# A change to a kernel

A Trainium2 kernel in Tile for eight cores. Each change is traced through the code before it is run; then its result is given, and at the end why.

## The inputs

From the reference program:

~~~python
kernel_name = 'mk_xattn_ffn_d1_seqx_r2_35db0b'
~~~

The reference program's inputs, by name, type and shape, before any split over the cores:

~~~text
x: bfloat16 [8, 1024, 512]
ctx_1024: bfloat16 [8, 64, 512]
L0_xattn_ln_l_w: bfloat16 [512]
L0_xattn_ln_l_b: bfloat16 [512]
L0_xattn_ln_c_w: bfloat16 [512]
L0_xattn_ln_c_b: bfloat16 [512]
L0_xattn_Wq: bfloat16 [512, 1024]
L0_xattn_Wkv: bfloat16 [512, 2048]
L0_xattn_Wo: bfloat16 [1024, 512]
L0_xattn_bo: bfloat16 [512]
L0_ffn_clip_x: bfloat16 [1]
L0_ffn_clip_down: bfloat16 [1]
L0_ffn_w_gate: bfloat16 [1408, 512]
L0_ffn_w_up: bfloat16 [1408, 512]
L0_ffn_w_down: bfloat16 [512, 1408]
~~~

## The kernel

This version passes the check below.

~~~python
from concourse import bass, mybir
from concourse.libnrt import (
    PhysicalAddress,
    get_dma_mask_from_physical,
    logical_to_physical_core_id,
)
F32 = mybir.dt.float32
BF16 = mybir.dt.bfloat16
I16 = mybir.dt.int16
ALU = mybir.AluOpType
ACT = mybir.ActivationFunctionType
AX = mybir.AxisListType
ENG = mybir.EngineType
P = 128
TOK = 1024
NT = TOK // P
DIM = 512
KD = DIM // P
H = 16
D = 64
S = 64
INNER = H * D
FF = 1408
NI = FF // P
EPS = 1e-5
QMAX = 127.0
GROUPS = [list(range(8))]
PW = 4 * KD * P
PD = NI * 64
O_SC = PW + PD
O_SD = O_SC + 8
PAY = O_SD + 2 * 64
def input_shard_spec():
    ax = ("core_a", "core_b", "hbm")
    return {
        "x": (ax, None, None),
        "ctx_1024": (ax, None, None),
        "L0_ffn_w_down": (ax, None),
    }
class Region:
    def __init__(self, pool, at):
        self.pool, self.at = pool, at
    def tile(self, shape, dtype, name):
        n = mybir.dt.size(dtype)
        for d in shape[1:]:
            n *= d
        off = self.at
        self.at += -(-n // 32) * 32
        return self.pool.tile(shape, dtype, name=name, offset=off)
def kernel(tc, ins, outs):
    nc = tc.nc
    out = outs[0]
    x_d = ins["x"][0]
    ctx_d = ins["ctx_1024"][0]
    PSUM = bass.MemoryType.PSUM
    pid_sp = nc.sync.partition_id()
    with (
        tc.tile_pool(name="const", bufs=1) as cp,
        tc.tile_pool(name="small", bufs=2) as sp,
        tc.tile_pool(name="big", bufs=1) as big_pool,
    ):
        lnv = cp.tile([16, P], BF16, name="lnv")
        for n, key in enumerate(("ln_c_w", "ln_c_b", "ln_l_w", "ln_l_b")):
            (nc.sync if n == 0 else nc.scalar).dma_start(
                lnv[4 * n:4 * n + 4, :], ins["L0_xattn_" + key][:].rearrange("(k p) -> k p", p=P)
            )
        clips = cp.tile([1, 2], BF16, name="clips")
        nc.scalar.dma_start(clips[:, 0:1], ins["L0_ffn_clip_x"][:].unsqueeze(0))
        nc.scalar.dma_start(clips[:, 1:2], ins["L0_ffn_clip_down"][:].unsqueeze(0))
        ident = cp.tile([P, P], BF16, name="ident")
        nc.gpsimd.memset(ident[:], 0.0)
        nc.gpsimd.affine_select(
            out=ident[:], in_=ident[:], compare_op=ALU.not_equal, fill=1.0, base=0,
            pattern=[[-1, P]], channel_multiplier=1,
        )
        ones_row = cp.tile([1, P], F32, name="ones_row")
        nc.gpsimd.memset(ones_row[:], 1.0)
        frac = cp.tile([1, P], BF16, name="frac")
        nc.gpsimd.memset(frac[:], 0.5)
        nhalf = cp.tile([P, NT], F32, name="nhalf")
        nc.gpsimd.memset(nhalf[:], -0.5)
        identf = cp.tile([P, P], F32, name="identf")
        ones64 = cp.tile([64, P], F32, name="ones64")
        x2 = cp.tile([P, NT, DIM], F32, name="x2")
        am = cp.tile([P, NT], F32, name="am")
        wall = cp.tile([P, 8, PAY], BF16, name="wall")
        sig = cp.tile([1, 2], F32, name="sig")
        sgr = cp.tile([1, 2, P], F32, name="sgr")
        gx = cp.tile([1, 8], F32, name="gx")
        gh = cp.tile([1, 8], F32, name="gh")
        dummy = cp.tile([1, 2], F32, name="dummy")
        big = big_pool
        pa = Region(big, 16 * 1024)
        with (
            tc.tile_pool(name="wk", bufs=2) as wk,
            tc.tile_pool(name="psA", bufs=2, space=PSUM) as ps,
        ):
            def ps_sc(shape, dtype):
                return ps.tile(shape, dtype, name="sc", tag="sc", bufs=4)
            def ps_et(shape, dtype):
                return ps.tile(shape, dtype, name="et", tag="et", bufs=2)
            def ps_av(shape, dtype):
                return ps.tile(shape, dtype, name="av", tag="av", bufs=2)
            ctx = pa.tile([S, DIM], BF16, name="ctx")
            nc.sync.dma_start(ctx[:], ctx_d)
            x = pa.tile([P, NT, DIM], BF16, name="x")
            xr = x_d.rearrange("(p t) d -> p t d", p=P)
            nc.sync.dma_start(x[:, 0:2, :], xr[:, 0:2, :])
            nc.sync.dma_start(x[:, 2:4, :], xr[:, 2:4, :])
            wkv_d = ins["L0_xattn_Wkv"][:, :].rearrange("(k p) n -> p k n", p=P)
            wq_d = ins["L0_xattn_Wq"][:, :].rearrange("(k p) n -> p k n", p=P)
            wq = big_pool.tile([P, KD, INNER], BF16, name="wq", offset=0)
            wk_s = big_pool.tile([P, KD, INNER], BF16, name="wk_s", offset=8 * 1024)
            nc.sync.dma_start(wk_s[:], wkv_d[:, :, 0:INNER])
            nc.sync.dma_start(wq[:], wq_d)
            nc.sync.dma_start(x[:, 4:8, :], xr[:, 4:8, :])
            w4 = pa.tile([P, 4, DIM], BF16, name="w4")
            t1 = 8 + pid_sp * 3 // 8
            for n, key in enumerate(("L0_ffn_w_gate", "L0_ffn_w_up")):
                wd = ins[key]
                nc.sync.dma_start(w4[:, 2 * n, :], wd[bass.ds(pid_sp * P, P), :])
                nc.sync.dma_start(w4[:, 2 * n + 1, :], wd[bass.ds(t1 * P, P), :])
            wdn = pa.tile([64, FF], BF16, name="wdn")
            nc.sync.dma_start(wdn[:], ins["L0_ffn_w_down"][:, :])
            wv_s = pa.tile([P, KD, INNER], BF16, name="wv_s")
            nc.sync.dma_start(wv_s[:], wkv_d[:, :, INNER:2 * INNER])
            bo = pa.tile([1, DIM], BF16, name="bo")
            nc.sync.dma_start(bo[:], ins["L0_xattn_bo"][:].unsqueeze(0))
            wo = pa.tile([P, 8, DIM], BF16, name="wo")
            nc.sync.dma_start(wo[:], ins["L0_xattn_Wo"][:, :].rearrange("(k p) n -> p k n", p=P))
            warm = pa.tile([P, DIM], BF16, name="warm")
            nc.vector.memset(warm[:], 0.0)
            def keep_warm(n, ps_=None):
                pw = (ps_ or ps_av)([P, DIM], F32)
                for _ in range(n):
                    nc.tensor.matmul(pw[:], warm[:, 0:P], warm[:], start=True, stop=True)
            kb = pa.tile([P, 8, P], BF16, name="kb")
            vb = pa.tile([P, 8, P], BF16, name="vb")
            nc.gpsimd.memset(kb[:], 0.0)
            nc.gpsimd.tensor_copy(identf[:], ident[:])
            nc.gpsimd.memset(ones64[:], 1.0)
            nc.gpsimd.memset(vb[:], 0.0)
            latT = pa.tile([P, KD, TOK], BF16, name="latT")
            lat = pa.tile([P, NT, DIM], BF16, name="lat")
            mv = pa.tile([P, NT, 2], F32, name="mv")
            rs = pa.tile([P, NT], F32, name="rs")
            lnp = pa.tile([P, 16], F32, name="lnp")
            ctxT = pa.tile([P, KD, S], BF16, name="ctxT")
            wqT = pa.tile([P, 8, DIM], BF16, name="wqT")
            a_s = pa.tile([P, KD, S * H], BF16, name="a_s")
            b_s = pa.tile([P, 8, DIM], BF16, name="b_s")
            pay = pa.tile([P, PAY], BF16, name="pay")
            payf = pay[:].bitcast(F32)
            es, scs, eTs = {}, {}, {}
            stats, pavs = {}, {}
            sq = pa.tile([P, DIM], BF16, name="sq")
            nm = pa.tile([P, NT], F32, name="nm")
            ss = pa.tile([P, NT], F32, name="ss")
            nmr = pa.tile([P, NT], F32, name="nmr")
            RD = DIM ** -0.5
            def lat_stats(t0, n):
                for t in range(t0, t0 + n):
                    st = sp.tile([P, 6], F32, name="st_x")
                    nc.vector.bn_stats(st[:], x[:, t, :])
                    nc.vector.bn_aggr(mv[:, t, :], st[:])
                sl = slice(t0, t0 + n)
                nc.vector.tensor_scalar(rs[:, sl], mv[:, sl, 1], 1.0 + EPS, EPS * EPS, ALU.mult, ALU.add)
                nc.gpsimd.tensor_tensor(rs[:, sl], rs[:, sl], nhalf[:, sl], ALU.pow)
            def lat_sums(t0, n):
                for t in range(t0, t0 + n):
                    nc.scalar.activation(sq[:], x[:, t, :], ACT.Copy, accum_out=mv[:, t, 0:1])
                sl = slice(t0, t0 + n)
                nc.gpsimd.tensor_scalar(nm[:, sl], mv[:, sl, 0], -RD / DIM, None, ALU.mult)
                nc.gpsimd.tensor_scalar(mv[:, sl, 0], mv[:, sl, 0], 1.0 / DIM, None, ALU.mult)
            def lat_squares(t0, n):
                for t in range(t0, t0 + n):
                    nc.scalar.activation(
                        sq[:], x[:, t, :], ACT.Square, scale=RD, bias=nm[:, t:t + 1], accum_out=mv[:, t, 1:2]
                    )
                sl = slice(t0, t0 + n)
                nc.gpsimd.tensor_scalar(rs[:, sl], mv[:, sl, 1], 1.0 + EPS, EPS * EPS, ALU.mult, ALU.add)
                nc.gpsimd.tensor_tensor(rs[:, sl], rs[:, sl], nhalf[:, sl], ALU.pow)
            def lat_norm(t0, n, engine=nc.vector):
                for t in range(t0, t0 + n):
                    engine.tensor_scalar(
                        lat[:, t, :], x[:, t, :], mv[:, t, 0:1], rs[:, t:t + 1], ALU.subtract, ALU.mult
                    )
            def lat_trans(t0, n):
                per = 1024 // (n * P)
                for k0 in range(0, KD, per):
                    pt = ps_et([P, per, n * P], BF16)
                    for kk in range(per):
                        for tt in range(n):
                            nc.tensor.transpose(
                                pt[:, kk, tt * P:(tt + 1) * P], lat[:, t0 + tt, (k0 + kk) * P:(k0 + kk + 1) * P],
                                ident[:],
                            )
                    for kk in range(per):
                        k = k0 + kk
                        nc.scalar.activation(
                            latT[:, k, t0 * P:(t0 + n) * P], pt[:, kk, :], ACT.Identity,
                            scale=lnp[:, 8 + k:9 + k], bias=lnp[:, 12 + k:13 + k],
                        )
            def kv_blocks(dst, wsrc, scl):
                pk = ps_sc([P, 8, S], F32)
                for m in range(8):
                    for k in range(KD):
                        nc.tensor.matmul(
                            pk[:, m, :], wsrc[:, k, m * P:(m + 1) * P], ctxT[:, k, :],
                            start=(k == 0), stop=(k == KD - 1),
                        )
                d4 = dst[:].rearrange("p m (s b) -> p m s b", b=2)
                if dst is vb:
                    nc.scalar.mul(d4[0:64, :, :, 0], pk[0:64], scl)
                else:
                    nc.vector.tensor_scalar(d4[0:64, :, :, 0], pk[0:64], scl, None, ALU.mult)
                nc.scalar.mul(d4[64:128, :, :, 1], pk[64:128], scl)
            def make_v():
                kv_blocks(vb, wv_s, 1.0)
            def make_b():
                for m in range(8):
                    pq = (ps_av if m % 2 == 0 else ps_et)([P, DIM], F32)
                    nc.tensor.matmul(pq[:], vb[:, m, :], wo[:, m, :], start=True, stop=(m > 0))
                    if m == 0:
                        nc.tensor.matmul(pq[:], frac[:], bo[:], start=False, stop=True)
                    nc.scalar.copy(b_s[:, m, :], pq[:])
            def scores(g):
                t0, n = groups[g]
                scs[g] = []
                es[g] = wk.tile([P, 1, S * H], BF16, name="e", bufs=6)
                for j in range(n):
                    t = t0 + j
                    hfs = [ps_sc([P, 512], F32) for _ in range(2)]
                    scs[g].append(hfs)
                    for k in range(KD):
                        for hf in range(2):
                            nc.tensor.matmul(
                                hfs[hf][:], latT[:, k, t * P:(t + 1) * P],
                                a_s[:, k, 512 * hf:512 * hf + 512],
                                start=(k == 0), stop=(k == KD - 1),
                            )
            def copy_scores(g):
                nc.scalar.copy(es[g][:, 0, 0:512], scs[g][0][0][:])
            def clip_scores(g):
                yield lambda: nc.vector.tensor_scalar(
                    es[g][:, 0, 512:1024], scs[g][0][1][:], 11.0, -11.0, ALU.min, ALU.max
                )
            def views(g):
                q = 8 * groups[g][1]
                ef = es[g][:, 0:groups[g][1], :].rearrange("p g c -> p (g c)")
                return q, ef, ef.rearrange("p (m s b) -> p m s b", m=q, b=2)
            def sub_max(g):
                q, ef, e4 = views(g)
                mx_t = wk.tile([P, 8, 32, 2], BF16, name="mx")
                mx = mx_t[:, 0:q]
                tt = nc.vector.tensor_tensor
                yield lambda: nc.vector.tensor_scalar(
                    ef[:, 0:512], ef[:, 0:512], 11.0, -11.0, ALU.min, ALU.max
                )
                yield lambda: tt(mx, e4[:, :, 0:32, :], e4[:, :, 32:64, :], ALU.max)
                for w in (16, 8, 4, 2, 1):
                    yield lambda: tt(mx[:, :, 0:w, :], mx[:, :, 0:w, :], mx[:, :, w:2 * w, :], ALU.max)
                yield lambda: tt(e4, e4, mx[:, :, 0:1, :].to_broadcast([P, q, S, 2]), ALU.subtract)
            def exponent(g):
                q, ef, e4 = views(g)
                nc.scalar.activation(ef, ef, ACT.Exp)
            def normalize(g):
                q, ef, e4 = views(g)
                tt = nc.vector.tensor_tensor
                sm_t = wk.tile([P, 8, 32, 2], BF16, name="sm")
                sm = sm_t[:, 0:q]
                sf_t = wk.tile([P, 8, 8, 2], F32, name="sf")
                sf = sf_t[:, 0:q]
                ri = wk.tile([P, 8, 1, 2], F32, name="ri")
                rib = wk.tile([P, 8, 1, 2], BF16, name="rib")
                yield lambda: tt(sm, e4[:, :, 0:32, :], e4[:, :, 32:64, :], ALU.add)
                yield lambda: tt(sm[:, :, 0:16, :], sm[:, :, 0:16, :], sm[:, :, 16:32, :], ALU.add)
                yield lambda: tt(sf, sm[:, :, 0:8, :], sm[:, :, 8:16, :], ALU.add)
                for w in (4, 2, 1):
                    yield lambda: tt(sf[:, :, 0:w, :], sf[:, :, 0:w, :], sf[:, :, w:2 * w, :], ALU.add)
                yield lambda: nc.vector.reciprocal(ri[:, 0:q], sf[:, :, 0:1, :])
                yield lambda: nc.vector.tensor_copy(rib[:, 0:q], ri[:, 0:q])
                yield lambda: tt(e4, e4, rib[:, 0:q].to_broadcast([P, q, S, 2]), ALU.mult)
            def in_turn(*lists):
                lists = list(lists)
                while lists:
                    for li in list(lists):
                        op = next(li, None)
                        if op is None:
                            lists.remove(li)
                        else:
                            op()
            def flip(g):
                e = es.pop(g)
                pet = ps_et([P, 8, P], BF16)
                for m in range(8):
                    nc.tensor.transpose(pet[:, m, :], e[:, 0, m * P:(m + 1) * P], ident[:])
                eT = wk.tile([P, 8, P], BF16, name="eT", bufs=3)
                if g < NT - 1:
                    nc.scalar.copy(eT[:], pet[:])
                else:
                    nc.scalar.copy(eT[:, 0:4, :], pet[:, 0:4, :])
                    nc.vector.tensor_copy(eT[:, 4:8, :], pet[:, 4:8, :])
                    keep_warm(6, ps_sc)
                eTs[g] = [eT]
            def attend(g):
                t0, n = groups[g]
                for j in range(n):
                    t = t0 + j
                    pav = ps_av([P, DIM], F32)
                    nc.tensor.matmul(pav[:], ident[:], x[:, t, :], start=True, stop=False)
                    for m in range(8):
                        nc.tensor.matmul(pav[:], eTs[g][j][:, m, :], b_s[:, m, :], start=False, stop=(m == 7))
                    pavs[t] = pav
            def copy_x2(t):
                c = slice(t, t + 1)
                if t in BN:
                    st = sp.tile([P, 6], F32, name="st_2")
                    nc.vector.bn_stats(st[:], pavs[t][:])
                    nc.vector.bn_aggr(mv[:, t, :], st[:])
                    nc.scalar.copy(x2[:, t, :], pavs[t][:])
                    nc.vector.tensor_scalar(ss[:, c], mv[:, t, 1:2], EPS, None, ALU.add)
                    nc.gpsimd.tensor_tensor(ss[:, c], ss[:, c], nhalf[:, c], ALU.pow)
                else:
                    nc.scalar.activation(x2[:, t, :], pavs.pop(t)[:], ACT.Identity, accum_out=nm[:, c])
                    nc.gpsimd.tensor_scalar(nm[:, c], nm[:, c], -RD / DIM, None, ALU.mult)
            def ln_stats(t):
                c = slice(t, t + 1)
                nc.scalar.activation(
                    sq[:], x2[:, t, :], ACT.Square, scale=RD, bias=nm[:, c], accum_out=ss[:, c]
                )
                nc.gpsimd.tensor_scalar(ss[:, c], ss[:, c], EPS, None, ALU.add)
                nc.gpsimd.tensor_tensor(ss[:, c], ss[:, c], nhalf[:, c], ALU.pow)
                nc.gpsimd.tensor_scalar(nmr[:, c], nm[:, c], 1.0 / RD, ss[:, c], ALU.mult, ALU.mult)
            def ln_norm(t):
                c = slice(t, t + 1)
                nc.gpsimd.tensor_scalar(xn[:, t, :], x2[:, t, :], ss[:, c], nmr[:, c], ALU.mult, ALU.add)
            def ln_max(t):
                nc.vector.tensor_reduce(
                    am[:, t:t + 1], xn[:, t, :], AX.X, ALU.max, apply_absolute_value=True
                )
            BN = (6, 7)
            groups = [(t, 1) for t in range(NT)]
            NG = len(groups)
            with tc.manual_schedule(engines={ENG.PE, ENG.Activation, ENG.DVE, ENG.Pool}):
                nc.scalar.activation(sig[:], clips[:], ACT.Sigmoid)
                nc.scalar.activation(dummy[:], ones_row[:, 0:2], ACT.Exp)
                keep_warm(9)
                st = sp.tile([S, 6], F32, name="st_c")
                nc.vector.bn_stats(st[:], ctx[:])
                mvc = sp.tile([S, 2], F32, name="mvc")
                nc.vector.bn_aggr(mvc[:], st[:])
                rc = sp.tile([S, 1], F32, name="rc")
                nc.vector.tensor_scalar(rc[:], mvc[:, 1:2], EPS, None, ALU.add)
                nc.gpsimd.tensor_tensor(rc[:], rc[:], nhalf[0:S, 0:1], ALU.pow)
                lat_stats(0, 2)
                pt = ps_et([P, 16], BF16)
                nc.tensor.transpose(pt[:], lnv[:], ident[0:16, 0:16])
                nc.vector.tensor_copy(lnp[:], pt[:])
                cn = pa.tile([S, DIM], BF16, name="cn")
                nc.vector.tensor_scalar(cn[:], ctx[:], mvc[:, 0:1], rc[:], ALU.subtract, ALU.mult)
                pt = ps_et([P, KD, S], BF16)
                for k in range(KD):
                    nc.tensor.transpose(pt[:, k, :], cn[:, k * P:(k + 1) * P], ident[0:S, 0:S])
                lat_norm(0, 2)
                for k in range(KD):
                    nc.vector.tensor_scalar(
                        ctxT[:, k, :], pt[:, k, :], lnp[:, k:k + 1], lnp[:, 4 + k:5 + k], ALU.mult, ALU.add
                    )
                lat_trans(0, 2)
                lat_stats(2, 2)
                keep_warm(3)
                kv_blocks(kb, wk_s, D ** -0.5)
                lat_norm(2, 2)
                keep_warm(4)
                for g in range(4):
                    pt = ps_et([P, 2, KD, P], BF16)
                    for mm in range(2):
                        for k in range(KD):
                            m = 2 * g + mm
                            nc.tensor.transpose(pt[:, mm, k, :], wq[:, k, m * P:(m + 1) * P], ident[:])
                    o = wqT[:, 2 * g:2 * g + 2, :].rearrange("p m c -> p (m c)")
                    i_ = pt[:].rearrange("p m k c -> p (m k c)")
                    if g % 2 == 0:
                        nc.vector.tensor_copy(o, i_)
                    else:
                        nc.scalar.copy(o, i_)
                for g in range(2):
                    for k in range(KD):
                        pq = ps_sc([P, 4, P], F32)
                        for mm in range(4):
                            m = 4 * g + mm
                            nc.tensor.matmul(
                                pq[:, mm, :], wqT[:, m, k * P:(k + 1) * P], kb[:, m, :], start=True, stop=True
                            )
                        o = a_s[:, k, 512 * g:512 * g + 512]
                        i_ = pq[:].rearrange("p a c -> p (a c)")
                        if k % 2 == 0:
                            nc.vector.tensor_copy(o, i_)
                        else:
                            nc.scalar.copy(o, i_)
                wam = pa.tile([P, 4], F32, name="wam")
                wsc = payf[:, O_SC // 2:O_SC // 2 + 4]
                winv = pa.tile([P, 4], F32, name="winv")
                wi = pa.tile([P, 4, DIM], I16, name="wi")
                dam = pa.tile([64, 1], F32, name="dam")
                dam2 = pa.tile([64, 2], F32, name="dam2")
                dsc = pa.tile([64, 1], F32, name="dsc")
                dinv = pa.tile([64, 1], F32, name="dinv")
                di = pa.tile([64, FF], I16, name="di")
                ddg = pa.tile([64, 64], F32, name="ddg")
                def weights_absmax():
                    for j in range(4):
                        yield lambda: nc.vector.tensor_reduce(
                            wam[:, j:j + 1], w4[:, j, :], AX.X, ALU.max, apply_absolute_value=True
                        )
                        if j % 2 == 1:
                            h_ = slice(j // 2 * (FF // 2), (j // 2 + 1) * (FF // 2))
                            yield lambda: nc.vector.tensor_reduce(
                                dam2[:, j // 2:j // 2 + 1], wdn[:, h_], AX.X, ALU.max, apply_absolute_value=True
                            )
                def weights_scale():
                    nc.vector.tensor_tensor(dam[:], dam2[:, 0:1], dam2[:, 1:2], ALU.max)
                    nc.vector.tensor_scalar(wsc, wam[:], 1.0 / QMAX, None, ALU.mult)
                    nc.vector.tensor_scalar(dsc[:], dam[:], 1.0 / QMAX, None, ALU.mult)
                    nc.vector.reciprocal(winv[:], wsc)
                    nc.vector.reciprocal(dinv[:], dsc[:])
                    nc.vector.tensor_scalar(ddg[:], identf[0:64, 0:64], dsc[:], None, ALU.mult)
                def weights_quant(j0, j1):
                    for j in range(j0, j1):
                        nc.gpsimd.tensor_scalar(wi[:, j, :], w4[:, j, :], winv[:, j:j + 1], None, ALU.mult)
                    if j0 == 0:
                        nc.scalar.mul(di[:], wdn[:], dinv[:])
                def weights_clip():
                    nc.vector.tensor_scalar(w4[:], wi[:], QMAX, -QMAX - 1.0, ALU.min, ALU.max)
                    nc.vector.tensor_scalar(wdn[:], di[:], QMAX, -QMAX - 1.0, ALU.min, ALU.max)
                def weights_flip(g):
                    if g < 2:
                        pt = ps_et([P, 2, KD, P], BF16)
                        for jj in range(2):
                            for k in range(KD):
                                nc.tensor.transpose(
                                    pt[:, jj, k, :], w4[:, 2 * g + jj, k * P:(k + 1) * P], ident[:]
                                )
                        return lambda: nc.scalar.copy(
                            pay[:, 2 * g * DIM:(2 * g + 2) * DIM], pt[:].rearrange("p j k c -> p (j k c)")
                        )
                    pt = ps_et([P, NI, 64], BF16)
                    for c in range(NI):
                        nc.tensor.transpose(pt[:, c, :], wdn[:, c * P:(c + 1) * P], ident[0:64, 0:64])
                    return lambda: nc.scalar.copy(pay[:, PW:PW + PD], pt[:].rearrange("p i c -> p (i c)"))
                def weights_scale_row():
                    pq = ps_av([P, 64], F32)
                    nc.tensor.matmul(pq[:], ones64[:], ddg[:], start=True, stop=True)
                    nc.scalar.copy(payf[:, O_SD // 2:O_SD // 2 + 64], pq[:])
                def weights_send():
                    with tc.collective(replica_groups=GROUPS, shared_outs=[wall[:]], sems=1) as cc:
                        (recv,) = cc.sems
                        inc = cc.remote_dma_broadcast_einops(
                            wall[:], pay[:], remote_sem=recv, repeat="R p f -> S p R f"
                        )
                        cc.wait_inc(recv, inc, acquire=[wall[:]])
                xn = big_pool.tile([P, NT, DIM], F32, name="xn", offset=0)
                am7 = pa.tile([P, 1], F32, name="am7")
                none = iter(())
                wmax = weights_absmax()
                on = lambda t: 0 <= t < NT
                lat_sums(4, 2)
                scores(0)
                copy_scores(0)
                in_turn(wmax)
                in_turn(clip_scores(0))
                weights_scale()
                lat_trans(2, 2)
                lat_squares(4, 2)
                scores(1)
                copy_scores(1)
                in_turn(sub_max(0))
                in_turn(clip_scores(1))
                lat_sums(6, 2)
                weights_quant(0, 2)
                scores(2)
                late = []
                for i in range(7):
                    in_turn(
                        normalize(i - 1) if on(i - 1) else none,
                        sub_max(i + 1) if on(i + 1) else none,
                        clip_scores(i + 2) if on(i + 2) else none,
                    )
                    exponent(i)
                    if i == 0:
                        lat_norm(4, 2)
                        lat_squares(6, 2)
                        weights_quant(2, 4)
                    if i == 1:
                        lat_norm(6, 2)
                    if i == 2:
                        weights_clip()
                    if 0 <= i - 2 <= 3:
                        flip(i - 2)
                    for f in late:
                        f()
                    late = []
                    if on(i + 2):
                        copy_scores(i + 2)
                    if on(i - 3):
                        copy_x2(i - 3)
                    if on(i - 4):
                        ln_stats(i - 4)
                    if on(i - 5):
                        ln_norm(i - 5)
                    if i == 0:
                        make_v()
                    if on(i + 3):
                        scores(i + 3)
                    if i == 0:
                        lat_trans(4, 2)
                    if i == 1:
                        make_b()
                        weights_scale_row()
                        lat_trans(6, 2)
                    if on(i - 2):
                        attend(i - 2)
                    if i in (2, 3, 4):
                        late.append(weights_flip(i - 2))
                    if i == 5:
                        weights_send()
                    if i >= 5:
                        flip(i - 1)
                exponent(7)
                in_turn(normalize(6), normalize(7))
                attend(5)
                copy_x2(4)
                ln_stats(3)
                ln_norm(2)
                flip(6)
                ln_stats(4)
                copy_x2(5)
                flip(7)
                attend(6)
                ln_max(0)
                for w_ in range(2):
                    nc.vector.tensor_scalar(
                        sgr[:, w_, :], ones_row[:], sig[:, w_:w_ + 1], 1.0 / QMAX, ALU.mult, ALU.mult
                    )
                ln_max(1)
                ln_max(2)
                ln_norm(3)
                ln_norm(4)
                ln_stats(5)
                attend(7)
                copy_x2(6)
                ln_norm(5)
                ln_max(3)
                nc.vector.tensor_scalar(
                    xn[:, 6, :], pavs[6][:], mv[:, 6, 0:1], ss[:, 6:7], ALU.subtract, ALU.mult
                )
                copy_x2(7)
                d7 = pa.tile([P, DIM], F32, name="d7")
                nc.vector.tensor_scalar(d7[:], pavs[7][:], mv[:, 7, 0:1], None, ALU.subtract)
                ln_max(6)
                nc.vector.tensor_reduce(am7[:], d7[:], AX.X, ALU.max, apply_absolute_value=True)
                ln_max(4)
                nc.vector.tensor_tensor(am[:, 7:8], am7[:], ss[:, 7:8], ALU.mult)
                ln_max(5)
                nc.scalar.mul(xn[:, 7, :], d7[:], ss[:, 7:8])
                nc.scalar.activation(dummy[:], ones_row[:, 0:2], ACT.Silu)
        def global_scale(vec, gbuf, which, pst):
            v1 = sp.tile([P, 1], F32, name="v1")
            nc.vector.tensor_reduce(v1[:], vec, AX.X, ALU.max)
            ptr = pst.tile([1, P], F32, name="ptr", tag="pt")
            nc.tensor.transpose(ptr[:], v1[:], identf[:])
            lm = cp.tile([1, 1], F32, name=f"lm{which}")
            nc.vector.tensor_reduce(lm[:], ptr[:], AX.X, ALU.max)
            with tc.collective(replica_groups=GROUPS, shared_outs=[gbuf[:]], sems=1) as cc:
                (recv,) = cc.sems
                inc = cc.remote_dma_broadcast_einops(gbuf[:], lm[:], remote_sem=recv, repeat="R p c -> S p (R c)")
                cc.wait_inc(recv, inc, acquire=[gbuf[:]])
            pb = pst.tile([P, 8], F32, name="pb", tag="pt")
            nc.tensor.matmul(pb[:], sgr[:, which, :], gbuf[:], start=True, stop=True)
            sb = cp.tile([P, 2], F32, name=f"sb{which}")
            nc.vector.tensor_reduce(sb[:, 0:1], pb[:], AX.X, ALU.max)
            nc.vector.reciprocal(sb[:, 1:2], sb[:, 0:1])
            return sb
        wallf = wall[:].rearrange("p r f -> p (r f)").bitcast(F32).rearrange("p (r f) -> p r f", r=8)
        recv_buf = None
        with (
            tc.tile_pool(name="wk2", bufs=2) as wk2,
            tc.tile_pool(name="ps_t2", bufs=2, space=PSUM) as ps_t2,
            tc.tile_pool(name="ps_g", bufs=3, space=PSUM) as ps_g,
        ):
            pb_ = Region(big_pool, 56 * 1024)
            sx = global_scale(am[:], gx, 0, ps_t2)
            xqT = big_pool.tile([P, KD, TOK], BF16, name="xqT", offset=16 * 1024)
            for t in range(NT):
                qi = wk2.tile([P, DIM], I16, name="qi")
                nc.vector.tensor_scalar(qi[:], xn[:, t, :], sx[:, 1:2], None, ALU.mult)
                qb = wk2.tile([P, DIM], BF16, name="qb")
                nc.vector.tensor_scalar(qb[:], qi[:], QMAX, -QMAX - 1.0, ALU.min, ALU.max)
                pt = ps_t2.tile([P, KD, P], BF16, name="pt", tag="pt")
                for k in range(KD):
                    nc.tensor.transpose(pt[:, k, :], qb[:, k * P:(k + 1) * P], ident[:])
                nc.scalar.copy(xqT[:, :, t * P:(t + 1) * P], pt[:])
            wsx = pb_.tile([P, 8, 4], F32, name="wsx")
            nc.vector.tensor_scalar(
                wsx[:], wallf[:, :, O_SC // 2:O_SC // 2 + 4], sx[:, 0:1], None, ALU.mult
            )
            def slot(i):
                return (i, 0) if i < 8 else (3 * (i - 8), 1)
            hb = pb_.tile([P, NI, TOK], BF16, name="hb")
            hm = pb_.tile([P, NI, 2], F32, name="hm")
            for hf in range(2):
                tok = slice(512 * hf, 512 * hf + 512)
                for i in range(NI):
                    r, e_ = slot(i)
                    pg = ps_g.tile([P, 512], F32, name="pg")
                    pu = ps_g.tile([P, 512], F32, name="pu")
                    for dst, base in ((pg, e_), (pu, 2 + e_)):
                        for k in range(KD):
                            o = base * DIM + k * P
                            nc.tensor.matmul(
                                dst[:], wall[:, r, o:o + P], xqT[:, k, tok], start=(k == 0), stop=(k == KD - 1)
                            )
                    sl = wk2.tile([P, 512], F32, name="sl")
                    nc.scalar.activation(sl[:], pg[:], ACT.Silu, scale=wsx[:, r, e_:e_ + 1])
                    nc.vector.scalar_tensor_tensor(
                        hb[:, i, tok], pu[:], wsx[:, r, 2 + e_:3 + e_], sl[:], ALU.mult, ALU.mult
                    )
                    nc.vector.tensor_reduce(
                        hm[:, i, hf:hf + 1], hb[:, i, tok], AX.X, ALU.max, apply_absolute_value=True
                    )
            sh = global_scale(hm[:].rearrange("p i h -> p (i h)"), gh, 1, ps_t2)
            sdh = pb_.tile([P, 8, 64], F32, name="sdh")
            ob = pb_.tile([P, NT, DIM], BF16, name="ob")
            hq = pb_.tile([P, NI, TOK], BF16, name="hq")
            outr = out.rearrange("b (p t) d -> p b t d", p=P)
            recv_buf = big_pool.tile([P, NT, 7, DIM], BF16, name="recv_buf", offset=0)
            his, pds = {}, {}
            def h_round(t, engine, i0, i1):
                if i0 == 0:
                    his[t] = wk2.tile([P, NI, P], I16, name="hi", bufs=3)
                o, i_ = his[t][:, i0:i1, :], hb[:, i0:i1, t * P:(t + 1) * P]
                if engine is nc.scalar:
                    nc.scalar.activation(o, i_, ACT.Copy, scale=sh[:, 1:2])
                else:
                    nc.vector.tensor_scalar(o, i_, sh[:, 1:2], None, ALU.mult)
            def h_clip(t, i0, i1):
                nc.vector.tensor_scalar(
                    hq[:, i0:i1, t * P:(t + 1) * P], his[t][:, i0:i1, :], QMAX, -QMAX - 1.0, ALU.min, ALU.max
                )
            def down(t):
                pds[t] = pd = ps_g.tile([P, DIM], F32, name="pd", tag="pg")
                for i in range(NI):
                    nc.tensor.matmul(
                        pd[:], hq[:, i, t * P:(t + 1) * P], wall[:, :, PW + i * 64:PW + (i + 1) * 64],
                        start=(i == 0), stop=(i == NI - 1),
                    )
            def finish_tile(t):
                tmp = wk2.tile([P, DIM], F32, name="tmp")
                nc.vector.tensor_tensor(tmp[:], pds.pop(t)[:], sdh[:].rearrange("p r c -> p (r c)"), ALU.mult)
                nc.vector.tensor_tensor(ob[:, t, :], tmp[:], x2[:, t, :], ALU.add)
            with tc.manual_schedule(engines={ENG.PE, ENG.Activation, ENG.DVE}):
                h_round(0, nc.scalar, 0, 5)
                h_round(0, nc.vector, 5, NI)
                h_clip(0, 0, 5)
                h_clip(0, 5, NI)
                nc.vector.tensor_scalar(
                    sdh[:], wallf[:, :, O_SD // 2:O_SD // 2 + 64], sh[:, 0:1], None, ALU.mult
                )
                h_round(1, nc.scalar, 0, NI)
                h_clip(1, 0, NI)
                h_round(2, nc.scalar, 0, NI)
                for t in range(NT):
                    down(t)
                    if t + 2 < NT:
                        h_clip(t + 2, 0, NI)
                    if t + 3 < NT:
                        h_round(t + 3, nc.scalar, 0, NI)
                    finish_tile(t)
                    nc.scalar.dma_start(outr[:, 0, t, :], ob[:, t, :])
            with tc.collective(replica_groups=GROUPS, shared_outs=[recv_buf[:]], sems=NT) as cc:
                for arm in tc.SwitchCoreId([ENG.Pool, ENG.SP], n=128):
                    rank = arm.logical % 8
                    base = arm.logical - rank
                    phys = [logical_to_physical_core_id(base + r, arm.node_id_4) for r in range(8)]
                    masks = [get_dma_mask_from_physical(int(arm) % 128 if r == rank else phys[r], phys[0]) for r in range(8)]
                    if rank == 0:
                        cc.wait_entry_barrier(synchronizes=[recv_buf[:]])
                        for t in range(NT):
                            n = sum(bin(masks[r]).count("1") for r in range(1, 8))
                            cc.wait_inc(cc.sems[t], n, acquire=[recv_buf[:, t, :, :]])
                            nc.sync.dma_start(outr[:, 1:8, t, :], recv_buf[:, t, :, :])
                    else:
                        pa0 = PhysicalAddress.from_phys(phys[0], node_id=arm.node_id_4)
                        for t in range(NT):
                            cc.remote_dma(
                                recv_buf[:, t, rank - 1, :], ob[:, t, :], remote_sem=cc.sems[t],
                                pid=pa0.pnc, routing_id=pa0.rid, dma_engine_mask=masks[rank],
                            )
~~~

## The check

Each version is built for the chip and then run in the instruction-level simulator with its race detector on. The run must end, and the outputs must be finite and agree with the reference within bounds. A version can fail by a data race, a semaphore race, a deadlock, NaN or inf, wrong values, a read of memory that it has not written, or a refusal by the build. The simulator fills memory that was never written with NaN and refuses most reads of bytes that still belong to an earlier tile. Tile gives a tile its slot at its first write; tiles of one tag take their slots in the order in which the code first writes them, while other ready work may be reordered; a deadlock over slots is found when the kernel is built.

## Change 1, to the kernel above

~~~diff
--- before.py
+++ after.py
@@ -1,3 +1,4 @@
+import itertools
 from concourse import bass, mybir
 from concourse.libnrt import (
     PhysicalAddress,
@@ -106,13 +107,16 @@
             x = pa.tile([P, NT, DIM], BF16, name="x")
             xr = x_d.rearrange("(p t) d -> p t d", p=P)
             nc.sync.dma_start(x[:, 0:2, :], xr[:, 0:2, :])
-            nc.sync.dma_start(x[:, 2:4, :], xr[:, 2:4, :])
             wkv_d = ins["L0_xattn_Wkv"][:, :].rearrange("(k p) n -> p k n", p=P)
             wq_d = ins["L0_xattn_Wq"][:, :].rearrange("(k p) n -> p k n", p=P)
             wq = big_pool.tile([P, KD, INNER], BF16, name="wq", offset=0)
             wk_s = big_pool.tile([P, KD, INNER], BF16, name="wk_s", offset=8 * 1024)
-            nc.sync.dma_start(wk_s[:], wkv_d[:, :, 0:INNER])
             nc.sync.dma_start(wq[:], wq_d)
+            for h_ in range(2):
+                nc.sync.dma_start(
+                    wk_s[:, :, 512 * h_:512 * h_ + 512], wkv_d[:, :, 512 * h_:512 * h_ + 512]
+                )
+            nc.sync.dma_start(x[:, 2:4, :], xr[:, 2:4, :])
             nc.sync.dma_start(x[:, 4:8, :], xr[:, 4:8, :])
             w4 = pa.tile([P, 4, DIM], BF16, name="w4")
             t1 = 8 + pid_sp * 3 // 8
@@ -201,24 +205,25 @@
                             latT[:, k, t0 * P:(t0 + n) * P], pt[:, kk, :], ACT.Identity,
                             scale=lnp[:, 8 + k:9 + k], bias=lnp[:, 12 + k:13 + k],
                         )
-            def kv_blocks(dst, wsrc, scl):
-                pk = ps_sc([P, 8, S], F32)
-                for m in range(8):
+            def kv_blocks(dst, wsrc, scl, m0, m1):
+                n = m1 - m0
+                pk = ps_sc([P, n, S], F32)
+                for m in range(m0, m1):
                     for k in range(KD):
                         nc.tensor.matmul(
-                            pk[:, m, :], wsrc[:, k, m * P:(m + 1) * P], ctxT[:, k, :],
+                            pk[:, m - m0, :], wsrc[:, k, m * P:(m + 1) * P], ctxT[:, k, :],
                             start=(k == 0), stop=(k == KD - 1),
                         )
-                d4 = dst[:].rearrange("p m (s b) -> p m s b", b=2)
+                d4 = dst[:, m0:m1, :].rearrange("p m (s b) -> p m s b", b=2)
                 if dst is vb:
                     nc.scalar.mul(d4[0:64, :, :, 0], pk[0:64], scl)
                 else:
                     nc.vector.tensor_scalar(d4[0:64, :, :, 0], pk[0:64], scl, None, ALU.mult)
                 nc.scalar.mul(d4[64:128, :, :, 1], pk[64:128], scl)
             def make_v():
-                kv_blocks(vb, wv_s, 1.0)
-            def make_b():
-                for m in range(8):
+                kv_blocks(vb, wv_s, 1.0, 0, 8)
+            def make_b(m0, m1):
+                for m in range(m0, m1):
                     pq = (ps_av if m % 2 == 0 else ps_et)([P, DIM], F32)
                     nc.tensor.matmul(pq[:], vb[:, m, :], wo[:, m, :], start=True, stop=(m > 0))
                     if m == 0:
@@ -367,13 +372,7 @@
                     nc.vector.tensor_scalar(
                         ctxT[:, k, :], pt[:, k, :], lnp[:, k:k + 1], lnp[:, 4 + k:5 + k], ALU.mult, ALU.add
                     )
-                lat_trans(0, 2)
-                lat_stats(2, 2)
-                keep_warm(3)
-                kv_blocks(kb, wk_s, D ** -0.5)
-                lat_norm(2, 2)
-                keep_warm(4)
-                for g in range(4):
+                def wq_trans(g):
                     pt = ps_et([P, 2, KD, P], BF16)
                     for mm in range(2):
                         for k in range(KD):
@@ -385,6 +384,15 @@
                         nc.vector.tensor_copy(o, i_)
                     else:
                         nc.scalar.copy(o, i_)
+                wq_trans(0)
+                wq_trans(1)
+                kv_blocks(kb, wk_s, D ** -0.5, 0, 4)
+                wq_trans(2)
+                wq_trans(3)
+                lat_trans(0, 2)
+                kv_blocks(kb, wk_s, D ** -0.5, 4, 8)
+                lat_stats(2, 2)
+                lat_norm(2, 2)
                 for g in range(2):
                     for k in range(KD):
                         pq = ps_sc([P, 4, P], F32)
@@ -409,30 +417,30 @@
                 dinv = pa.tile([64, 1], F32, name="dinv")
                 di = pa.tile([64, FF], I16, name="di")
                 ddg = pa.tile([64, 64], F32, name="ddg")
-                def weights_absmax():
-                    for j in range(4):
+                def gate_up_absmax(j0, j1):
+                    for j in range(j0, j1):
                         yield lambda: nc.vector.tensor_reduce(
                             wam[:, j:j + 1], w4[:, j, :], AX.X, ALU.max, apply_absolute_value=True
                         )
-                        if j % 2 == 1:
-                            h_ = slice(j // 2 * (FF // 2), (j // 2 + 1) * (FF // 2))
-                            yield lambda: nc.vector.tensor_reduce(
-                                dam2[:, j // 2:j // 2 + 1], wdn[:, h_], AX.X, ALU.max, apply_absolute_value=True
-                            )
-                def weights_scale():
+                def gate_up_scale():
+                    nc.vector.tensor_scalar(wsc, wam[:], 1.0 / QMAX, None, ALU.mult)
+                    nc.vector.reciprocal(winv[:], wsc)
+                    for j in range(4):
+                        nc.gpsimd.tensor_scalar(wi[:, j, :], w4[:, j, :], winv[:, j:j + 1], None, ALU.mult)
+                def gate_up_clip():
+                    nc.vector.tensor_scalar(w4[:], wi[:], QMAX, -QMAX - 1.0, ALU.min, ALU.max)
+                def down_absmax(j):
+                    h_ = slice(j * (FF // 2), (j + 1) * (FF // 2))
+                    nc.vector.tensor_reduce(
+                        dam2[:, j:j + 1], wdn[:, h_], AX.X, ALU.max, apply_absolute_value=True
+                    )
+                def down_scale():
                     nc.vector.tensor_tensor(dam[:], dam2[:, 0:1], dam2[:, 1:2], ALU.max)
-                    nc.vector.tensor_scalar(wsc, wam[:], 1.0 / QMAX, None, ALU.mult)
                     nc.vector.tensor_scalar(dsc[:], dam[:], 1.0 / QMAX, None, ALU.mult)
-                    nc.vector.reciprocal(winv[:], wsc)
                     nc.vector.reciprocal(dinv[:], dsc[:])
                     nc.vector.tensor_scalar(ddg[:], identf[0:64, 0:64], dsc[:], None, ALU.mult)
-                def weights_quant(j0, j1):
-                    for j in range(j0, j1):
-                        nc.gpsimd.tensor_scalar(wi[:, j, :], w4[:, j, :], winv[:, j:j + 1], None, ALU.mult)
-                    if j0 == 0:
-                        nc.scalar.mul(di[:], wdn[:], dinv[:])
-                def weights_clip():
-                    nc.vector.tensor_scalar(w4[:], wi[:], QMAX, -QMAX - 1.0, ALU.min, ALU.max)
+                    nc.scalar.mul(di[:], wdn[:], dinv[:])
+                def down_clip():
                     nc.vector.tensor_scalar(wdn[:], di[:], QMAX, -QMAX - 1.0, ALU.min, ALU.max)
                 def weights_flip(g):
                     if g < 2:
@@ -445,7 +453,7 @@
                         return lambda: nc.scalar.copy(
                             pay[:, 2 * g * DIM:(2 * g + 2) * DIM], pt[:].rearrange("p j k c -> p (j k c)")
                         )
-                    pt = ps_et([P, NI, 64], BF16)
+                    pt = ps_sc([P, NI, 64], BF16)
                     for c in range(NI):
                         nc.tensor.transpose(pt[:, c, :], wdn[:, c * P:(c + 1) * P], ident[0:64, 0:64])
                     return lambda: nc.scalar.copy(pay[:, PW:PW + PD], pt[:].rearrange("p i c -> p (i c)"))
@@ -463,95 +471,98 @@
                 xn = big_pool.tile([P, NT, DIM], F32, name="xn", offset=0)
                 am7 = pa.tile([P, 1], F32, name="am7")
                 none = iter(())
-                wmax = weights_absmax()
                 on = lambda t: 0 <= t < NT
+                late = []
+                S_AT = {0: 3, 1: 4, 2: 5, 3: 6}
+                def step(i):
+                    for f in late:
+                        f()
+                    late.clear()
+                    if on(i - 1):
+                        flip(i - 1)
+                    if i == 5:
+                        scores(7)
+                    if on(i + 2):
+                        copy_scores(i + 2)
+                        in_turn(clip_scores(i + 2))
+                    if i == 0:
+                        lat_squares(6, 2)
+                    if i == 1:
+                        lat_norm(6, 2)
+                        down_absmax(0)
+                    if i == 2:
+                        gate_up_clip()
+                        down_absmax(1)
+                        down_scale()
+                    if i == 3:
+                        down_clip()
+                    if on(i - 5):
+                        ln_max(i - 5)
+                    m_ops = sub_max(i + 1) if on(i + 1) else none
+                    for _ in range(2):
+                        in_turn(itertools.islice(m_ops, 1))
+                    in_turn(normalize(i), m_ops)
+                    if i == 0:
+                        lat_norm(4, 2)
+                    if on(i - 2):
+                        copy_x2(i - 2)
+                    if on(i - 3):
+                        ln_stats(i - 3)
+                    if on(i - 4):
+                        ln_norm(i - 4)
+                    if i == 0:
+                        make_v()
+                    if i == 1:
+                        make_b(4, 8)
+                    if i in S_AT:
+                        scores(S_AT[i])
+                    if i in (0, 2):
+                        lat_trans(4 + i, 2)
+                    if i == 0:
+                        make_b(0, 4)
+                    if i in (3, 4):
+                        late.append(weights_flip(i - 3))
+                    if i == 4:
+                        late.append(weights_flip(2))
+                    if on(i - 1):
+                        attend(i - 1)
+                    if i == 4:
+                        weights_scale_row()
+                    if on(i + 1):
+                        exponent(i + 1)
                 lat_sums(4, 2)
                 scores(0)
                 copy_scores(0)
-                in_turn(wmax)
+                in_turn(gate_up_absmax(0, 3))
                 in_turn(clip_scores(0))
-                weights_scale()
                 lat_trans(2, 2)
-                lat_squares(4, 2)
                 scores(1)
                 copy_scores(1)
-                in_turn(sub_max(0))
+                in_turn(sub_max(0), gate_up_absmax(3, 4))
+                exponent(0)
+                gate_up_scale()
                 in_turn(clip_scores(1))
+                lat_squares(4, 2)
                 lat_sums(6, 2)
-                weights_quant(0, 2)
                 scores(2)
-                late = []
-                for i in range(7):
-                    in_turn(
-                        normalize(i - 1) if on(i - 1) else none,
-                        sub_max(i + 1) if on(i + 1) else none,
-                        clip_scores(i + 2) if on(i + 2) else none,
-                    )
-                    exponent(i)
-                    if i == 0:
-                        lat_norm(4, 2)
-                        lat_squares(6, 2)
-                        weights_quant(2, 4)
-                    if i == 1:
-                        lat_norm(6, 2)
-                    if i == 2:
-                        weights_clip()
-                    if 0 <= i - 2 <= 3:
-                        flip(i - 2)
-                    for f in late:
-                        f()
-                    late = []
-                    if on(i + 2):
-                        copy_scores(i + 2)
-                    if on(i - 3):
-                        copy_x2(i - 3)
-                    if on(i - 4):
-                        ln_stats(i - 4)
-                    if on(i - 5):
-                        ln_norm(i - 5)
-                    if i == 0:
-                        make_v()
-                    if on(i + 3):
-                        scores(i + 3)
-                    if i == 0:
-                        lat_trans(4, 2)
-                    if i == 1:
-                        make_b()
-                        weights_scale_row()
-                        lat_trans(6, 2)
-                    if on(i - 2):
-                        attend(i - 2)
-                    if i in (2, 3, 4):
-                        late.append(weights_flip(i - 2))
-                    if i == 5:
-                        weights_send()
-                    if i >= 5:
-                        flip(i - 1)
-                exponent(7)
-                in_turn(normalize(6), normalize(7))
-                attend(5)
-                copy_x2(4)
-                ln_stats(3)
-                ln_norm(2)
-                flip(6)
-                ln_stats(4)
-                copy_x2(5)
+                for i in range(5):
+                    step(i)
+            with tc.manual_schedule(engines={ENG.PE, ENG.Activation, ENG.DVE}):
+                step(5)
+                weights_send()
+                step(6)
+                step(7)
+                copy_x2(6)
+                ln_stats(5)
+                ln_norm(4)
                 flip(7)
-                attend(6)
-                ln_max(0)
+                ln_max(3)
                 for w_ in range(2):
                     nc.vector.tensor_scalar(
                         sgr[:, w_, :], ones_row[:], sig[:, w_:w_ + 1], 1.0 / QMAX, ALU.mult, ALU.mult
                     )
-                ln_max(1)
-                ln_max(2)
-                ln_norm(3)
-                ln_norm(4)
-                ln_stats(5)
                 attend(7)
-                copy_x2(6)
                 ln_norm(5)
-                ln_max(3)
                 nc.vector.tensor_scalar(
                     xn[:, 6, :], pavs[6][:], mv[:, 6, 0:1], ss[:, 6:7], ALU.subtract, ALU.mult
                 )
~~~

### Trace

1. Hunks, in the diff's order.
   - `import itertools`.
   - Loads: `wq` comes earlier, `wk_s` arrives as two 512-column halves, and `x[:, 2:4]` goes after them.
   - `kv_blocks` takes `m0, m1` (`sc` tag, `pk` of [128, n, 64]). `make_b` takes `m0, m1` (`av` and `et`).
   - Preamble: `wq_trans(g)` is split out (`et`), interleaved with two `kv_blocks` halves. `keep_warm(3)` and `keep_warm(4)` go.
   - Weight helpers are split into gate/up and down parts.
   - `weights_flip(2)` moves from `et` to `sc`.
   - The loop becomes `step(i)`: steps 0–4 under a schedule with Pool, steps 5–7 and the tail under one without Pool. `weights_send` follows step 5.

2. Loads. `kv_blocks(kb, ..., 0, 4)` reads columns `m * P` for m = 0..3, that is 0..511, exactly the first half. The call with 4, 8 reads 512..1023. Together the DMAs cover `wk_s`. `wq` occupies 0–8 KiB and `wk_s` 8–16 KiB, as before.

3. `kv_blocks` shapes. For (4, 8), `pk` is [128, 4, 64] F32, 1024 bytes, inside one 2 KiB bank, indexed `m - m0` = 0..3. `d4` is [128, 4, 64, 2], so `d4[0:64, :, :, 0]` and `pk[0:64]` are both [64, 4, 64]. The test `dst is vb` still sees the whole tile. Each m completes its k chain before the next m starts in the bank, so a later start flag cuts no open group. The zeros between come from the `kb` memset on the whole tile.

4. Preamble `et` slots (2). The `lnv` transpose takes slot 0 and is read by the `lnp` copy; the `cn` transpose takes slot 1 and is read by the four `ctxT` ops. Both readers precede `wq_trans(0)` and `wq_trans(1)`. Each `wq_trans` emits its own copy at once. `lat_trans(0, 2)` has `per = 1024 // 256 = 4`, so it takes one tile and its four ACT reads follow. `lat_norm(0, 2)` still stands before it, and `lat_norm(2, 2)` before `lat_trans(2, 2)`. No slot waits on a reader emitted later.

5. Weight scales. Does `gate_up_scale` read `wam` before all four columns exist? `gate_up_absmax(0, 3)` writes 0..2, and `in_turn(sub_max(0), gate_up_absmax(3, 4))` writes column 3; `gate_up_scale` comes after. Lambdas run as soon as they are yielded, so their late-bound `j` is right. `gate_up_clip` at step 2 overwrites `w4` after Pool read it into `wi`. `down_absmax` 0 and 1 run in steps 1 and 2, before `down_scale`, which also writes `di` and `ddg`; `down_clip` is in step 3. All producers precede.

6. Steps by hand, softmax part.
   - Before step 0: scores 0, 1 and 2 are emitted, 0 and 1 copied and clipped, `sub_max(0)` and `exponent(0)` done. `scores(2)` reuses the `sc` slots of scores 0, whose readers are emitted.
   - Step 0: copy and clip 2; `sub_max(1)`; `normalize(0)`; `make_v` (one `sc`); `scores(3)`; `lat_trans(4, 2)`; `make_b(0, 4)`; `exponent(1)`.
   - Step 1: `flip(0)`; copy and clip 3; `sub_max(2)` with `normalize(1)`; `make_b(4, 8)`; `scores(4)`; `attend(0)`; `exponent(2)`. All eight `b_s` blocks exist before `attend(0)`.
   - Step 3: `scores(6)`, after `lat_trans(6, 2)` in step 2, itself after `lat_norm(6, 2)` in step 1 and `lat_squares(6, 2)` in step 0.
   - Step 5: `scores(7)` immediately before `copy_scores(7)`.
   - Step 6: `sub_max(7)`, `exponent(7)`. Step 7: `normalize(7)`, then `flip(7)` in the tail.
   
   `itertools.islice(m_ops, 1)` takes one op without losing the next. Six `e` slots suffice: `es[6]` is first written at step 4, after `flip(0)` at step 1.

7. Delayed copies: can a pending `weights_flip` hold a slot that PE needs before the copy is emitted? Step 3 emits flip 0 into `et`; no further `et` tile is written until step 4, whose first lines run `late`. Step 4 emits flip 1 into `et` and flip 2 into `sc`, where scores 6 have already been copied and clipped. Step 5 runs both copies before `flip(4)` and `scores(7)`. Flip 2 needs 11 × 64 × 2 = 1408 bytes, one bank. The slot cycle does not form.

8. `av` slots (2). Step 4: `copy_x2(2)`, then `attend(3)`, then the `weights_scale_row` tile with its immediate ACT copy; the slots of pav 1 and 2 are free. Step 7: `copy_x2(5)`, then `attend(6)`. In the tail `attend(7)` takes the slot of pav 5, while pav 6 stays live for `xn[:, 6, :]`. Two tiles live, two slots. `keep_warm(6, ps_sc)` in `flip(7)` uses `sc`, where scores 7 are drained.

9. Normalization bookkeeping. `copy_x2` runs 0..5 in steps 2..7, then 6 and 7; `ln_stats` 0..4 in steps 3..7, then 5; `ln_norm` 0..3 in steps 4..7, then 4 and 5. `ln_max` runs 0..2 in steps 5..7, then 3; the retained tail does 6, 4 and 5, and column 7 through `am7`. All eight `am` columns are written, columns 0–6 each after its `xn`. The first `xn` write, in step 4, lands on bytes of `wq` and `wk_s`, last read in the preamble.

10. `weights_send`. Is `pay` complete? Columns 0–1023 are copied at the start of step 4; 1024–2047 and 2048–2751 at the start of step 5; `wsc` fills 2752–2759; the scale row fills 2760–2887 in step 4. `PAY` = 2888. The send follows step 5, so all is written. Pool is now ordered by the scheduler instead of the code, but its tensor operations touch tracked tiles (`nm`, `ss`, `nmr`, `xn`) and hold no PSUM, which GpSimd cannot reach, as the Trainium skill's PSUM page says. The receive needs peers' sends, which depend on local work. The expansion of `tc.collective` is not printed.

11. Second schedule block. Copies in `late` and tiles `es` and `pavs` cross from the first block as ordinary tracked tiles; the pools stay open around both blocks. DVE waits on Pool for `ss`, ACT on Pool for `nm`, Pool on ACT; all follow code order, so no cycle is found.

12. Weighing. No fault is met. The riskiest new access is the `weights_flip(2)` tile in `sc`, whose copy crosses from the first schedule block to the second; `for f in late:` at the head of step 5, ahead of `scores(7)`, closes it. What remains is unseen scheduler behaviour with Pool released around a collective. The forecast is a pass.

Verdict before the run: it passes the check (chance of passing: 86 in 100).

### Result

The version passed the check.

## Why change 1 passed

A near version deadlocked:

~~~text
concourse.bass_interp.DeadlockException: Deadlock detected!
Tile et_881 (needed by I-882, InstMatmult from kernel.py::302) is waiting for a slot of tag 'et' (without tag= or offset=, a tile's tag is its name) of pool 'psA' (bufs=2); all of that tag's slots are held by et_843, et_852.
If the tiles on a line above must be live at the same time, raise bufs= for their tag or give some of them another tag.
Core 0, ins I-883, InstMatmult from kernel.py::302 deadlocked waiting for instruction I-882, InstMatmult from kernel.py::302 to start in instruction I-883
[cut]
~~~

From that version to this one:

~~~diff
--- before.py
+++ after.py
@@ -454,5 +454,5 @@
                             pay[:, 2 * g * DIM:(2 * g + 2) * DIM], pt[:].rearrange("p j k c -> p (j k c)")
                         )
-                    pt = ps_et([P, NI, 64], BF16)
+                    pt = ps_sc([P, NI, 64], BF16)
                     for c in range(NI):
                         nc.tensor.transpose(pt[:, c, :], wdn[:, c * P:(c + 1) * P], ident[0:64, 0:64])
@@ -476,9 +476,9 @@
                 S_AT = {0: 3, 1: 4, 2: 5, 3: 6}
                 def step(i):
-                    if on(i - 1):
-                        flip(i - 1)
                     for f in late:
                         f()
                     late.clear()
+                    if on(i - 1):
+                        flip(i - 1)
                     if i == 5:
                         scores(7)
~~~

The place most likely to break is the two-slot `et` tag around the delayed copies. `weights_flip` transposes at once, but its `nc.scalar.copy` into `pay` is appended to `late` and issued one step later. At the end of step 4, both `weights_flip(1)` and `weights_flip(2)` are pending.

In the near version both sat in `et`, and step 5 began with `flip(4)` before `for f in late:`. The message has et_881 waiting while et_843 and et_852 hold both slots. Counted from the diff's hunk headers, line 302 is the `nc.tensor.transpose` in `flip`, so et_881 is `flip(4)`'s `pet`; the step from et_843 to et_852 fits a tile and the eight transposes of `weights_flip(1)`, so the holders are the two weight tiles. PE waited for a slot whose releasing copies stood behind `flip(4)`'s own `nc.scalar.copy(eT[:], pet[:])` on the scheduled ACT stream, and that copy needed the transposes: a cycle.

Here `late` runs first, so both copies precede `flip(4)`, and `pt = ps_sc([P, NI, 64], BF16)` leaves one `et` slot free anyway. Either edit alone seems enough (not run). In `sc`, the scores of tile 6 are read in step 4 by `copy_scores` and the clip, so the four slots suffice. The deciding rule, that a new tile needs a slot of its tag at its first write and waits while all of that tag's slots are held, comes from the message and the check's text.

The trace in hindsight. Step 7 decided it: it found the pending copies, their order before `flip(4)`, and the move to `sc`, which are exactly the lines the near version lacked. One wording in step 9 is wrong without consequence: the first `xn` write, `ln_norm(0)`, covers only bytes 0–2047, inside `wq`; it is the whole 16 KiB tile that lies over both `wq` and `wk_s`. The `av` order in step 8, the 2888 columns of `pay` in step 10 and the writing of all eight `am` columns in step 9 all hold. Steps 10 and 11 left the expansion of `tc.collective` and the scheduling of Pool outside the second block open; the result settles both for the build and the simulator, not for the chip.

To carry over. When PSUM tiles are filled now and copied out in a later step under `tc.manual_schedule`, count the pending tiles per tag at the step boundary and, where they hold all of that tag's slots, check that one of their copies is issued before the next tile of that tag is written.
